# A change to a kernel

A Trainium2 kernel in Tile. Each change is traced through the code before it is run; then its result is given, and at the end why.

## The inputs

From the reference program:

~~~python
kernel_name = 'mk_hybrid_d2_jaxref_r8_1f246b'
~~~

The reference program's inputs, by name, type and shape:

~~~text
L0_attn_a_x: float32 [4, 1024, 128]
L0_attn_a_Wq: float32 [128, 1024]
L0_attn_a_Wk: float32 [128, 1024]
L0_attn_a_Wv: float32 [128, 1024]
L0_attn_a_Wo: float32 [1024, 128]
L0_attn_a_bo: float32 [128]
L0_attn_b_ln_w: float32 [128]
L0_attn_b_ln_b: float32 [128]
L0_attn_b_uv_w: float32 [640, 128]
L0_attn_b_uv_b: float32 [640]
L0_attn_b_gamma: float32 [2, 128]
L0_attn_b_beta: float32 [2, 128]
L0_attn_b_w: float32 [127]
L0_attn_b_o_w: float32 [128, 256]
L0_attn_b_o_b: float32 [128]
L0_ffn_Wr: float32 [128, 8]
L0_ffn_W1: float32 [8, 128, 512]
L0_ffn_b1: float32 [8, 512]
L0_ffn_W2: float32 [8, 512, 128]
L0_ffn_b2: float32 [8, 128]
L1_attn_a_ln_gamma: float32 [128]
L1_attn_a_ln_beta: float32 [128]
L1_attn_a_W_in: float32 [512, 128]
L1_attn_a_conv_w: float32 [256, 1, 4]
L1_attn_a_conv_b: float32 [256]
L1_attn_a_W_xproj: float32 [48, 256]
L1_attn_a_W_dt: float32 [256, 16]
L1_attn_a_b_dt: float32 [256]
L1_attn_a_A_log: float32 [256, 16]
L1_attn_a_D_param: float32 [256]
L1_attn_a_W_out: float32 [128, 256]
L1_attn_b_W_attn: float32 [128, 384]
L1_attn_b_b_attn: float32 [384]
L1_attn_b_W_proj: float32 [128, 128]
L1_attn_b_b_proj: float32 [128]
L1_ffn_w_gate: int32 [384, 128]
L1_ffn_w_up: int32 [384, 128]
L1_ffn_w_down: int32 [128, 384]
~~~

## The kernel

This version passes the check below. Parts that the changes do not touch are left out, as marked.

~~~python
import math
from contextlib import ExitStack
import numpy as np
import concourse.bass as bass
import concourse.tile as tile
from concourse import mybir
from concourse._compat import with_exitstack
from concourse.masks import make_identity
F32 = mybir.dt.float32
BF16 = mybir.dt.bfloat16
I32 = mybir.dt.int32
AF = mybir.ActivationFunctionType
ALU = mybir.AluOpType
AX = mybir.AxisListType
PSUM = bass.MemoryType.PSUM
DRAM = bass.MemoryType.DRAM
P = 128
B = 4
T = 1024
C = 128
NC = T // P
EPS = 1e-5
HEADS = 16
DH_A = 64
DH_B = 8
NEXP = 8
TOPK = 2
FF = 512
CAP = int(T / NEXP * 1.25)
# ... lines 30 to 33 left out
D_CONV = 4
DT_RANK = 16
HID = 384
MASKED = -3.0e38
SPAN = T - P
def _log1p():
    n = 10
    at = 0.5 + 0.5 * np.cos(np.pi * (np.arange(n) + 0.5) / n)
# ... lines 42 to 44 left out
class Kernel:
    def __init__(self, ctx: ExitStack, tc: tile.TileContext, ins: dict, out):
        self.tc, self.nc, self.ins, self.out = tc, tc.nc, ins, out
        nc = self.nc
        self.const = ctx.enter_context(tc.tile_pool(name="const", bufs=1))
        self.dram = ctx.enter_context(tc.tile_pool(name="dram", bufs=1, space=DRAM))
# ... lines 51 to 54 left out
        self.ident = self.const.tile([P, P], F32, name="ident")
# ... lines 56 to 59 left out
    def load(self, pool, name, shape=None, src=None, dtype=F32, engine=None):
        ap = self.ins[name] if src is None else src
        t = pool.tile(list(shape or ap.shape), dtype, name="w_" + name)
        (engine or self.nc.sync).dma_start(t, ap)
        return t
# ... lines 65 to 89 left out
    def transposed(self, psum, out, in_, weight=None, bias=None):
        nc = self.nc
        for h in range(2):
            pt = psum.tile([P, 512], F32, tag="pt", name="pt")
            for c in range(4):
                nc.tensor.transpose(pt[:, c * P : (c + 1) * P], in_[:, h * 4 + c, :], self.ident)
            dst = out[:, h * 512 : (h + 1) * 512]
            if weight is None:
                self.evacuate(dst, pt)
            else:
                nc.vector.tensor_scalar(dst, pt, weight, bias, ALU.mult, ALU.add)
    def order(self):
        last = []
        def pin(ins):
            if last:
                self.tc.add_manual_dep(
                    ins.ins, last[0].ins.name,
                    mybir.DependencyInfo(mybir.DependencyClass.NoSync, mybir.DependencyReason.DATA),
                    reason="order",
                )
            last[:] = [ins]
            return ins
        return pin
    def xb(self, b):
        return self.x[:, b * NC : (b + 1) * NC, :]
class AttentionA:
    Q = 2
    NQ = NC // 2
    NS = 3
# ... lines 119 to 128 left out
    def __call__(self):
        k, tc, nc = self.k, self.k.tc, self.k.nc
        wq, wk, wv, wo, bo = self.wq, self.wk, self.wv, self.wo, self.bo
        Q, NQ, NS, NP = self.Q, self.NQ, self.NS, HEADS // 2
        scale = 1.0 / math.sqrt(DH_A)
        with self.stack as ctx:
            one = ctx.enter_context(tc.tile_pool(name="a_one", bufs=1))
            sb = ctx.enter_context(tc.tile_pool(name="a_sb", bufs=2))
# ... lines 137 to 141 left out
            ident_b = one.tile([P, P], BF16, name="ident_b")
            make_identity(nc, ident_b)
            mask = one.tile([P, T], BF16, name="mask")
# ... lines 145 to 166 left out
                xl = one.tile([P, NC, C], F32, tag="xl", name="xl")
# ... lines 168 to 171 left out
                xts[b] = sb.tile([P, T], F32, tag="xt", name="xt")
# ... lines 173 to 188 left out
                def features(to, w, h):
                    half = slice(h * 512, (h + 1) * 512)
                    ps = ps_m.tile([P, 512], F32, tag="m", name="ps")
                    pe(nc.tensor.matmul(ps, w[:, cols], xts[b][:, half], start=True, stop=True))
                    if w is wq:
                        nc.scalar.mul(to[:, half], ps, scale)
                    else:
                        nc.vector.tensor_copy(to[:, half], ps)
                def values(h):
                    ps = ps_m.tile([P, 2, 2 * P], F32, tag="m", name="ps")
                    for c in range(2):
                        j = h * 2 + c
                        pe(nc.tensor.matmul(
                            ps[:, c, :], xts[b][:, j * P : (j + 1) * P], wv[:, g * P : (g + 2) * P],
                            start=True, stop=True,
                        ))
                    k.evacuate(both[:, h * 2 : h * 2 + 2, :], ps)
# ... lines 206 to 218 left out
                def product(h):
                    half = slice(h * 512, (h + 1) * 512)
                    ps = ps_m.tile([P, 512], F32, tag="m", name="ps")
                    pe(nc.tensor.matmul(ps, wo[:, g, :], ot[:, half], start=True, stop=True))
                    if g == 0:
                        nc.vector.tensor_copy(acc[:, half], ps)
                    else:
                        nc.vector.tensor_tensor(acc[:, half], ps, acc[:, half], ALU.add)
# ... lines 227 to 239 left out
                tops = sb.tile([P, 2, Q, 2], F32, tag="tops", name="tops", bufs=3)
# ... lines 241 to 271 left out
                        parts = sb.tile([P, NS, 2, Q], BF16, tag="parts", name="parts", bufs=4)
                        rest = sb.tile([P, 2, Q], F32, tag="rest", name="rest")
# ... lines 274 to 286 left out
            def ahead():
                while done[0] < done[1] + self.LEAD:
                    got = next(first, 0)
                    if got is None:
                        pieces.pop(0)[1]()
                    elif got:
                        done[0] += got
                    else:
                        break
            before, waiting = [], []
            def outputs(n, gq):
                p, parts = units.pop((n, gq))
                last = (gq + 1) * Q - 1
                for step in range(gq + 1):
                    products = []
                    for jb in (2 * step, 2 * step + 1):
# ... lines 303 to 309 left out
                        pt = sb.tile([P, 2, Q * P], F32, tag=f"pt{jb % 2}", name="pt")
# ... lines 311 to 321 left out
                    while waiting:
                        waiting.pop(0)()
# ... lines 324 to 329 left out
                    waiting.append(
# ... lines 331 to 337 left out
            def product(n, gq, o, products, last, at_end):
                for jb, lo, pt in products:
                    for h in range(2):
                        feats = slice(h * DH_A, (h + 1) * DH_A)
                        pe(nc.tensor.matmul(
                            o[feats, 0, lo:], pairs[n]["v"][:, jb, feats], pt[:, h, lo:],
                            start=jb == 0, stop=jb == last,
                        ))
                if at_end:
                    if gq == 0:
                        pairs[n]["o"] = sb.tile([P, T], F32, tag="ot", name="ot")
                    share = sb.tile([P, Q * P], F32, tag="share", name="share")
                    nc.scalar.copy(share, o[:, 1])
                    nc.vector.tensor_tensor(
                        pairs[n]["o"][:, gq * Q * P : (gq + 1) * Q * P], o[:, 0], share, ALU.mult
                    )
# ... lines 354 to 366 left out
            while waiting:
                while before:
                    before.pop(0)()
                waiting.pop(0)()
# ... lines 371 to 373 left out
class Mixture:
    def __init__(self, k: Kernel):
# ... lines 376 to 391 left out
        self.before = w.tile([P, P], F32, name="before")
        nc.gpsimd.memset(self.before, 1.0)
        nc.gpsimd.affine_select(
            out=self.before, in_=self.before, compare_op=ALU.is_gt, fill=0.0, base=0,
            pattern=[[1, P]], channel_multiplier=-1,
# ... lines 397 to 399 left out
    def __call__(self):
        k, tc, nc, ex = self.k, self.k.tc, self.k.nc, self
        NB = B * CAP
        with ExitStack() as ctx:
            one = ctx.enter_context(tc.tile_pool(name="m_one", bufs=1))
            sb = ctx.enter_context(tc.tile_pool(name="m_sb", bufs=2))
            dram = ctx.enter_context(tc.tile_pool(name="m_dram", bufs=1, space=DRAM))
            buf = one.tile([P, NEXP, B, CAP], F32, name="buf")
            rows = one.tile([P, B, NC, TOPK], I32, name="rows")
            share = one.tile([P, B, NC, TOPK], F32, name="share")
            y_rows = dram.tile([NEXP * NB, C], F32, name="y_rows")
            def route(b, xt, psum):
# ... lines 412 to 421 left out
                top = column("top8")
# ... lines 423 to 430 left out
                hot, prob, first = [], [], []
# ... lines 432 to 463 left out
                for n in range(TOPK):
                    mine = sb.tile(shape, F32, tag="mine", name="mine")
                    nc.vector.tensor_tensor(mine, hot[n], pos, ALU.mult)
                    at = column(f"at{n}")
# ... lines 468 to 499 left out
            with tc.tile_pool(name="m_psum", bufs=2, space=PSUM) as psum, tc.tile_pool(
                name="m_acc", bufs=1, space=PSUM
            ) as accs:
                for b in range(B):
                    xl = sb.tile([P, NC, C], F32, tag="xl", name="xl")
                    k.normalize(xl, k.xb(b))
                    xt = sb.tile([P, T], F32, tag="xt", name="xt")
                    k.transposed(psum, xt, xl)
                    dispatch(b, xl, route(b, xt, psum), accs)
            with tc.tile_pool(name="m_ph", bufs=4, space=PSUM) as ps_h, tc.tile_pool(
                name="m_py", bufs=4, space=PSUM
            ) as ps_y:
                half = NB // 2
                for e in range(NEXP):
                    src = buf[:, e, :, :].rearrange("p b s -> p (b s)")
                    hid = sb.tile([P, FF // P, NB], F32, tag="hid", name="hid")
                    for g in range(FF // P):
                        for h in range(2):
# ... lines 518 to 523 left out
                            bias = ex.b1[:, e * (FF // P) + g : e * (FF // P) + g + 1]
# ... lines 525 to 530 left out
                        ps = ps_y.tile([P, C], F32, tag="py", name="py")
# ... lines 532 to 540 left out
                for b in range(B):
                    for c in range(NC):
                        xc = k.x[:, b * NC + c, :]
                        for n in range(TOPK):
                            got = sb.tile([P, C], F32, tag="got", name="got", bufs=8)
# ... lines 546 to 552 left out
class GatedAttention:
    def __init__(self, k: Kernel):
        self.k, nc, w = k, k.nc, k.const
        self.bias = self.relative_bias()
# ... lines 557 to 563 left out
    def relative_bias(self):
# ... lines 565 to 568 left out
        with k.tc.tile_pool(name="rel", bufs=1) as pool:
            dram = k.dram.tile([P, pitch], F32, name="rel_rows")
# ... lines 571 to 578 left out
        bias = k.const.tile([P, T + SPAN], F32, name="rel_bias")
        nc.sync.dma_start(bias, bass.AP(dram.tensor, P - 1, [[pitch - 1, P], [1, T + SPAN]]))
        return bias
    def __call__(self):
        k, tc, nc = self.k, self.k.tc, self.k.nc
        uvw, uvb, uvb_v, ln, gb = self.uvw, self.uvb, self.uvb_v, self.ln, self.gb
        ow, ob, bias = self.ow, self.ob, self.bias
        with ExitStack() as ctx:
            one = ctx.enter_context(tc.tile_pool(name="g_one", bufs=1))
            cos, sin = k.load(one, "cosT"), k.load(one, "sinT")
            sb = ctx.enter_context(tc.tile_pool(name="g_sb", bufs=2))
            ps_t = ctx.enter_context(tc.tile_pool(name="g_pt", bufs=2, space=PSUM))
            ps_s = ctx.enter_context(tc.tile_pool(name="g_ps", bufs=2, space=PSUM))
# ... lines 592 to 594 left out
            scale = 1.0 / math.sqrt(128)
            def prepare(b):
                xl = sb.tile([P, NC, C], F32, tag="xl", name="xl")
# ... lines 598 to 604 left out
                xt = sb.tile([P, T], F32, tag="xt", name="xt")
                k.transposed(ps_t, xt, xn, ln[:, 0:1], ln[:, 1:2])
                ut = one.tile([P, NE, T], F32, tag="ut", name="ut")
                base = one.tile([P, T], F32, tag="base", name="base")
                for g in (0, 1, 4):
                    for h in range(2):
                        half = slice(h * 512, (h + 1) * 512)
                        ps = ps_t.tile([P, 512], F32, tag="pt", name="ps")
# ... lines 613 to 619 left out
                    ps = ps_t.tile([P, 2, E_GAU], F32, tag="pt", name="ps")
# ... lines 621 to 629 left out
                turned = []
# ... lines 631 to 642 left out
            def attend(b, ut, v, q, kk):
                gated = one.tile([P, NE, T], F32, tag="gated", name="gated")
                for h in range(2):
                    half = slice(h * 512, (h + 1) * 512)
                    acc = [ps_a.tile([P, 512], F32, tag=f"acc{e}", name="acc") for e in range(NE)]
                    waiting = None
                    def product(j, r, acc=acc):
                        for e in range(NE):
                            nc.tensor.matmul(
                                acc[e], v[:, j, e * P : (e + 1) * P], r, start=j == 0, stop=j == NC - 1
                            )
                    for j in range(NC):
                        ps = ps_s.tile([P, 512], F32, tag="s", name="ps")
                        nc.tensor.matmul(ps, kk[:, j * P : (j + 1) * P], q[:, half], start=True, stop=True)
                        r = sb.tile([P, 512], F32, tag="r", name="r", bufs=3)
                        y = h * 512 - j * P + SPAN
                        nc.vector.scalar_tensor_tensor(
                            r, ps, scale, bias[:, y : y + 512], ALU.mult, ALU.add
                        )
                        nc.scalar.activation(r, r, AF.Relu)
                        nc.scalar.activation(r, r, AF.Square)
                        if waiting is not None:
                            product(*waiting)
                        waiting = (j, r)
                    product(*waiting)
                    for e in range(NE):
                        nc.vector.tensor_tensor(gated[:, e, half], acc[e], ut[:, e, half], ALU.mult)
                for c in range(NC):
                    ps = ps_t.tile([P, 512], F32, tag="pt", name="ps")
                    for e in range(NE):
                        nc.tensor.matmul(
                            ps[:, :C], gated[:, e, c * P : (c + 1) * P], ow[:, e, :],
                            start=e == 0, stop=e == NE - 1,
                        )
                    xc = k.x[:, b * NC + c, :]
                    nc.vector.tensor_tensor(xc, ps[:, :C], xc, ALU.add)
            for b in range(B):
                attend(b, *prepare(b))
class StateSpace:
# ... lines 682 to 697 left out
    def with_taps(self, pool, psum):
        k, nc, NG = self.k, self.k.nc, self.NG
        out = pool.tile([P, D_CONV, D_INNER], F32, name="w_taps")
        for g in range(NG):
            cols = slice(g * P, (g + 1) * P)
            ps = psum.tile([P, T], F32, tag="pt", name="ps")
            nc.tensor.transpose(ps[:, :C], self.w_in[:, cols], k.ident)
            rows = pool.tile([P, D_CONV, C], F32, tag="tap_rows", name="tap_rows")
            for t in range(D_CONV):
                nc.vector.tensor_scalar(rows[:, t, :], ps[:, :C], self.per[:, g, t : t + 1], None, ALU.mult)
            ps = psum.tile([P, T], F32, tag="pt", name="ps")
# ... lines 709 to 714 left out
        e = tmp.tile([P, NC, C], F32, tag="xl", name="e").rearrange("p c d -> p (c d)")
        acc = tmp.tile([P, NC, C], F32, tag="xn", name="acc").rearrange("p c d -> p (c d)")
        nc.scalar.activation(e, ps, AF.Abs, bias=bias)
        nc.scalar.activation(out, ps, AF.Relu, bias=bias)
        nc.scalar.activation(e, e, AF.Exp, scale=-1.0)
# ... lines 720 to 726 left out
    def __call__(self):
        k, tc, nc, NG = self.k, self.k.tc, self.k.nc, self.NG
        per = self.per
        PAD = D_CONV - 1
        NPROJ = DT_RANK + 2 * D_STATE
        with ExitStack() as ctx:
            one = ctx.enter_context(tc.tile_pool(name="s_one", bufs=1))
            sb = ctx.enter_context(tc.tile_pool(name="s_sb", bufs=2))
            dram = ctx.enter_context(tc.tile_pool(name="s_dram", bufs=2, space=DRAM))
            ps_t = ctx.enter_context(tc.tile_pool(name="s_pt", bufs=1, space=PSUM))
            ps_h = ctx.enter_context(tc.tile_pool(name="s_ph", bufs=2, space=PSUM))
# ... lines 738 to 740 left out
            xt = one.tile([P, PAD + T], F32, name="xt")
            nc.gpsimd.memset(xt[:, :PAD], 0.0)
            ready = {}
            def prepare(b):
                xl = one.tile([P, NC, C], F32, tag="xl", name="xl")
# ... lines 746 to 751 left out
                ps = ps_t.tile([P, T], F32, tag="pt", name="ps")
# ... lines 753 to 761 left out
                    ps = ps_t.tile([P, T], F32, tag="pt", name="ps")
# ... lines 763 to 770 left out
                    ps = ps_t.tile([P, T], F32, tag="pt", name="ps")
# ... lines 772 to 779 left out
                ps = ps_t.tile([P, T], F32, tag="pt", name="ps")
                for half in HALVES:
                    for g in range(NG):
                        nc.tensor.matmul(
                            ps[:NPROJ, half], self.w_x[:, g, :], u[:, g, half], start=g == 0, stop=g == NG - 1
                        )
                nc.scalar.copy(proj, ps[:NPROJ, :])
                b_rows = dram.tile([D_STATE, T], F32, tag="b_rows", name="b_rows")
                nc.sync.dma_start(b_rows, proj[DT_RANK : DT_RANK + D_STATE, :])
                ps = ps_t.tile([P, NC, NPROJ], F32, tag="pt", name="ps")
                for c in range(NC):
                    nc.tensor.transpose(ps[:, c, :], proj[:, c * P : (c + 1) * P], k.ident[:NPROJ, :NPROJ])
                by_time = sb.tile([P, NC, D_STATE], F32, tag="by_time", name="by_time")
                nc.scalar.copy(by_time, ps[:, :, DT_RANK + D_STATE :])
# ... lines 794 to 796 left out
                yield
                for g in range(NG):
                    ps = ps_t.tile([P, T], F32, tag="pt", name="ps")
                    for half in HALVES:
                        nc.tensor.matmul(
                            ps[:, half], self.w_dt[:, g * P : (g + 1) * P], proj[:DT_RANK, half],
                            start=True, stop=True,
                        )
                    yield from self.softplus(delta[:, g, :], ps, per[:, g, D_CONV + 1 : D_CONV + 2], one)
                    nc.vector.tensor_tensor(du[:, g, :], delta[:, g, :], u[:, g, :], ALU.mult)
                    yield
            def scan(b, meanwhile):
                gate, u, b_rows, by_time, delta, du = ready.pop(b)
                acc = ps_y.tile([P, NC, D_INNER], F32, tag="y", name="acc")
                for n in range(D_STATE):
                    bs = sb.tile([P, T], F32, tag="bs", name="bs")
                    nc.sync.dma_start(bs, b_rows[n : n + 1, :].to_broadcast([P, T]))
                    states = []
                    for g in range(NG):
                        decay = sb.tile([P, T], F32, tag="decay", name="decay")
                        nc.scalar.activation(decay, delta[:, g, :], AF.Exp, scale=self.a[:, g, n : n + 1])
                        st = sb.tile([P, T], F32, tag="st", name="st", bufs=4)
                        nc.vector.tensor_tensor(st, du[:, g, :], bs, ALU.mult)
                        nc.vector.tensor_tensor_scan(st, decay, st, 0.0, ALU.mult, ALU.add)
                        states.append(st)
                    for c in range(0, NC, 2):
                        ps = ps_h.tile([P, 2, D_INNER], F32, tag="h", name="ps")
                        for m in range(2):
                            for g in range(NG):
                                nc.tensor.transpose(
                                    ps[:, m, g * P : (g + 1) * P], states[g][:, (c + m) * P : (c + m + 1) * P],
                                    k.ident,
# ... lines 829 to 832 left out
                        nc.tensor.matmul(
                            acc[:, c : c + 2, :].rearrange("p c d -> p (c d)"), k.ident,
                            hc.rearrange("p c d -> p (c d)"), start=n == 0, stop=n == D_STATE - 1,
                        )
                    next(meanwhile, None)
                for _ in meanwhile:
                    pass
                y_rows = one.tile([P, NC, D_INNER], F32, tag="y_rows", name="y_rows")
                for c in range(0, NC, 4):
                    nc.scalar.copy(y_rows[:, c : c + 4, :], acc[:, c : c + 4, :])
                for g in range(NG):
                    ps = ps_t.tile([P, T], F32, tag="pt", name="ps")
                    for c in range(NC):
                        nc.tensor.transpose(
                            ps[:, c * P : (c + 1) * P], y_rows[:, c, g * P : (g + 1) * P], k.ident
                        )
                    y = u[:, g, :]
                    nc.vector.scalar_tensor_tensor(
                        y, y, per[:, g, D_CONV + 2 : D_CONV + 3], ps, ALU.mult, ALU.add
                    )
                    nc.vector.tensor_tensor(y, y, gate[:, g, :], ALU.mult)
                ps = ps_t.tile([P, NC, C], F32, tag="pt", name="ps")
# ... lines 855 to 860 left out
                nc.vector.tensor_tensor(k.xb(b), ps, k.xb(b), ALU.add)
            for _ in prepare(0):
                pass
            for b in range(B):
                scan(b, prepare(b + 1) if b + 1 < B else iter(()))
class GatedFFN:
    def __init__(self, k: Kernel):
# ... lines 868 to 870 left out
        self.up = self.scaled("wuT", [P, HID], k.ins["wuT"])
        self.down = self.scaled("wdT", [P, NG, C], k.ins["wdT"].rearrange("(g p) c -> p g c", p=P))
    def scaled(self, name, shape, src):
        k = self.k
        with k.tc.tile_pool(name="int_" + name, bufs=1) as pool:
            whole = k.load(pool, name, shape, src, I32)
            t = k.const.tile(shape, F32, name="f_" + name)
            k.nc.vector.tensor_scalar(t, whole, float(np.float32(1.0 / 127.0)), None, ALU.mult)
        return t
    def __call__(self):
        k, tc, nc, NG = self.k, self.k.tc, self.k.nc, self.NG
        with ExitStack() as ctx:
            sb = ctx.enter_context(tc.tile_pool(name="f_sb", bufs=2))
            ps_t = ctx.enter_context(tc.tile_pool(name="f_pt", bufs=2, space=PSUM))
            ps_f = ctx.enter_context(tc.tile_pool(name="f_pf", bufs=2, space=PSUM))
            ps_o = ctx.enter_context(tc.tile_pool(name="f_po", bufs=2, space=PSUM))
            for b in range(B):
                xl = sb.tile([P, NC, C], F32, tag="xl", name="xl")
                k.normalize(xl, k.xb(b))
                xt = sb.tile([P, T], F32, tag="xt", name="xt")
                k.transposed(ps_t, xt, xl)
                for h in range(2):
                    half = slice(h * 512, (h + 1) * 512)
                    hid = sb.tile([P, NG, 512], F32, tag="hid", name="hid")
                    for g in range(NG):
                        cols = slice(g * P, (g + 1) * P)
                        pg = ps_f.tile([P, 512], F32, tag="gate", name="pg")
                        nc.tensor.matmul(pg, self.gate[:, cols], xt[:, half], start=True, stop=True)
                        pu = ps_f.tile([P, 512], F32, tag="up", name="pu")
                        nc.tensor.matmul(pu, self.up[:, cols], xt[:, half], start=True, stop=True)
                        nc.scalar.activation(hid[:, g, :], pg, AF.Silu)
                        nc.vector.tensor_tensor(hid[:, g, :], hid[:, g, :], pu, ALU.mult)
                    for c in range(4):
                        ps = ps_o.tile([P, C], F32, tag="o", name="ps")
                        for g in range(NG):
                            nc.tensor.matmul(
                                ps, hid[:, g, c * P : (c + 1) * P], self.down[:, g, :],
                                start=g == 0, stop=g == NG - 1,
                            )
                        xc = k.x[:, b * NC + h * 4 + c, :]
                        nc.vector.tensor_tensor(xc, ps, xc, ALU.add)
class AttentionB:
    G = 4
    NS = 3
    ROWS = NS * NS * DH_B
    FULL = ROWS + NS
    VW = 32
    NB = 3
    def __init__(self, k: Kernel):
        self.k, w = k, k.const
        self.wq_t = k.load(w, "WqbT")
        self.wk_t = k.load(w, "WkbT")
        self.wv = k.load(w, "Wvb")
        self.rot = k.load(w, "rot")
        self.b_qk = k.load(w, "bqk")
        self.b_v = k.broadcast_row(w, "bv", C)
        self.wp = k.load(w, "Wproj")
        self.bp = k.broadcast_row(w, "bproj", C)
    def __call__(self):
        k, tc, nc = self.k, self.k.tc, self.k.nc
        G, NS, ROWS, FULL, VW = self.G, self.NS, self.ROWS, self.FULL, self.VW
        NGR, NB, VS = HEADS // G, self.NB, DH_B + 1
        by_feature = "c (g a d) -> c g d a"
# ... lines 934 to 960 stand in the diff
                nc.vector.memset(k4[n][64:P], -1.0)
            vx = [one.tile([P, NC, HEADS * VS + VW - VS], F32, name=f"vx_{n}") for n in range(2)]
            for n in range(2):
                nc.gpsimd.memset(vx[n], 1.0)
            turned = []
            for n, src in enumerate((self.wq_t, self.wk_t)):
                ps = ps_t.tile([P, C], F32, tag="pt", name="ps")
                nc.tensor.matmul(ps, src, self.rot, start=True, stop=True)
                w = one.tile([P, C], F32, name=f"w_turned{n}")
                nc.vector.tensor_copy(
                    w.rearrange("c (g d a) -> c g d a", g=NGR, d=DH_B),
                    ps.rearrange(by_feature, g=NGR, d=DH_B),
                )
                turned.append(w)
            bias = one.tile([P, 2], F32, name="b_turned")
            ps = ps_t.tile([P, 2], F32, tag="pt", name="ps")
            rot = one.tile([P, C], F32, name="rot_by_feature")
            nc.vector.tensor_copy(
                rot.rearrange("c (g d a) -> c g d a", g=NGR, d=DH_B),
                self.rot.rearrange(by_feature, g=NGR, d=DH_B),
            )
# ... lines 982 to 1030 stand in the diff
                    bass.AP(parts[1].tensor, parts[1].offset + g * NS * part, [[0, NS], [G * T, NS * DH_B], [1, G * T]]),
                )
                for i in range(NS):
                    nc.gpsimd.dma_start(
                        q4[at % NB][i * NS * DH_B : (i + 1) * NS * DH_B],
                        bass.AP(
                            parts[0].tensor, parts[0].offset + (g * NS + i) * part,
                            [[0, NS], [G * T, DH_B], [1, G * T]],
                        ),
                    )
            def maxima(at):
                qq, kk = q4[at % NB], k4[at % NB]
                for hq in range(2):
                    tops = sb.tile([P, 2, G, 4], F32, tag="tops", name="tops")
                    for n in range(4):
# ... lines 1046 to 1172 stand in the diff
LOADS = [AttentionA, GatedAttention, GatedFFN, StateSpace, AttentionB, Mixture]
@with_exitstack
def kernel_body(ctx: ExitStack, tc: tile.TileContext, ins: dict, out: bass.AP):
    k = Kernel(ctx, tc, ins, out)
    made = {layer: layer(k) for layer in LOADS if layer in LAYERS}
    for layer in LAYERS:
        made[layer]()
    for b in range(B):
        tc.nc.sync.dma_start(
            out[b * T : (b + 1) * T, :].rearrange("(c p) d -> p c d", p=P), k.xb(b)
        )
def rope_tables():
    half = C // 2
    freq = (10000.0 ** (np.arange(half) / half)).astype(np.float32)
    angle = (freq[:, None] * np.arange(T, dtype=np.float32)[None, :]).astype(np.float64)
    cos, sin = np.cos(angle).astype(np.float32), np.sin(angle).astype(np.float32)
    return np.concatenate([cos, cos]), np.concatenate([-sin, sin])
def head_rotation():
    theta = np.float32(1.0) / np.float32(10000.0) ** (np.arange(0, DH_B, 2, dtype=np.float32) / DH_B)
    angle = np.arange(HEADS, dtype=np.float32)[:, None] * theta[None, :]
    cos, sin = np.cos(angle).reshape(-1), np.sin(angle).reshape(-1)
    even, odd = np.arange(0, C, 2), np.arange(1, C, 2)
    rot = np.zeros((C, C), np.float32)
    rot[even, even], rot[odd, even] = cos, -sin
    rot[odd, odd], rot[even, odd] = cos, sin
    return rot
def laid_out(i: dict) -> dict:
    f = np.ascontiguousarray
    cos, sin = rope_tables()
    return {
        "x": f(i["L0_attn_a_x"].reshape(B * T, C)),
# ... lines 1204 to 1244 left out
        "heads": np.repeat(np.eye(HEADS, dtype=np.float32), DH_B, axis=0),
# ... lines 1246 to 1253 left out
def build(arrays):
# ... lines 1255 to 1260 left out
    out = nc.dram_tensor("out_0_dram", (B * T, C), F32, kind="ExternalOutput").ap()
# ... lines 1262 to 1264 left out
def kernel(**inputs):
# ... lines 1266 to 1269 left out
    return r.results[0]["out_0_dram"].reshape(B, T, C)
~~~

## The check

Each version is built for the chip and then run in the instruction-level simulator with its race detector on. The run must end, and the outputs must be finite and agree with the reference within bounds. A version can fail by a data race, a semaphore race, a deadlock, NaN or inf, wrong values, a read of memory that it has not written, or a refusal by the build. The simulator fills memory that was never written with NaN and refuses most reads of bytes that still belong to an earlier tile. Tile gives a tile its slot at its first write; tiles of one tag take their slots in the order in which the code first writes them, while other ready work may be reordered; a deadlock over slots is found when the kernel is built. The race detector takes semaphore waits and drains, with what follows from them, as order. Queue order serves between TensorE's matmuls and transposes, except in the row-tile case below; on another engine it does not order a compute instruction's write after an earlier compute instruction's read, whatever the distance. It also counts as data races, when nothing orders them, two engines on one PSUM bank and 32-partition quadrant, reads included; two matmuls from different row tiles of one tiling mode into one bank and quadrant; and two Pool instructions in which different Q7 cores both read or both write the same 16 partitions, the cores being counted from each operand's start partition. A wait on an engine's compute instruction covers its earlier compute instructions. Most reads of SBUF or PSUM bytes last written under another tensor's name are refused, padding included.

## Change 1, to the kernel above

~~~diff
--- before.py
+++ after.py
@@ -934,27 +934,26 @@
         with ExitStack() as ctx:
             one = ctx.enter_context(tc.tile_pool(name="b_one", bufs=1))
             sb = ctx.enter_context(tc.tile_pool(name="b_sb", bufs=2))
+            dram = ctx.enter_context(tc.tile_pool(name="b_dram", bufs=4, space=DRAM))
             ps_s = ctx.enter_context(tc.tile_pool(name="b_ps", bufs=2, space=PSUM))
             ps_x = ctx.enter_context(tc.tile_pool(name="b_px", bufs=2, space=PSUM))
-            pe = k.order()
             ps_o = ctx.enter_context(tc.tile_pool(name="b_po", bufs=1, space=PSUM))
             ps_t = ctx.enter_context(tc.tile_pool(name="b_pt", bufs=1, space=PSUM))
+            pe = k.order()
             parts = [k.dram.tile([NGR, NS, DH_B, G, T], BF16, name=f"b_parts{m}") for m in range(2)]
             scale = 1.0 / math.sqrt(DH_B)
             ident_b = one.tile([P, P], BF16, name="ident_b")
             make_identity(nc, ident_b)
-            mask = one.tile([P, 512], BF16, name="mask")
-            nc.gpsimd.memset(mask, 0.0)
-            nc.gpsimd.affine_select(
-                out=mask[:, 512 - P :], in_=mask[:, 512 - P :], compare_op=ALU.is_ge, fill=MASKED, base=0,
-                pattern=[[-1, P]], channel_multiplier=1,
-            )
-            later = one.tile([P, P], BF16, name="later")
-            nc.gpsimd.memset(later, 0.0)
-            nc.gpsimd.affine_select(
-                out=later, in_=later, compare_op=ALU.is_ge, fill=MASKED, base=0, pattern=[[1, P]],
-                channel_multiplier=-1,
-            )
+            masks = []
+            for n, (step, up) in enumerate(((-1, 1), (1, -1))):
+                m = one.tile([P, P], BF16, name=f"mask{n}")
+                nc.gpsimd.memset(m, 0.0)
+                nc.gpsimd.affine_select(
+                    out=m, in_=m, compare_op=ALU.is_ge, fill=MASKED, base=0, pattern=[[step, P]],
+                    channel_multiplier=up,
+                )
+                masks.append(m)
+            by_query, by_key = masks
             q4 = [one.tile([P, G, T], BF16, name=f"q4_{n}") for n in range(NB)]
             k4 = [one.tile([P, G, T], BF16, name=f"k4_{n}") for n in range(NB)]
             for n in range(NB):
@@ -982,49 +981,57 @@
             nc.tensor.matmul(ps, rot, self.b_qk, start=True, stop=True)
             nc.vector.tensor_copy(bias, ps)
             outs = {}
+            pieces, later = [], []
             def prepare(b):
                 xl = one.tile([P, NC, C], F32, tag="xl", name="xl")
                 k.normalize(xl, k.xb(b))
-                xt = one.tile([P, T], F32, tag="xt", name="xt")
-                k.transposed(ps_t, xt, xl)
                 nc.gpsimd.tensor_tensor(
                     k.xb(b), k.xb(b), self.bp.unsqueeze(1).to_broadcast([P, NC, C]), ALU.add
                 )
-                for m, w in enumerate(turned):
-                    full = one.tile([P, T], F32, tag=f"full{m}", name="full")
+                xt = one.tile([P, T], F32, tag="xt", name="xt")
+                outs[b] = sb.tile([P, NC, C], F32, tag="o", name="o_all")
+                def across(h):
+                    ps = ps_t.tile([P, 512], F32, tag="pt", name="ps")
+                    for c in range(4):
+                        pe(nc.tensor.transpose(ps[:, c * P : (c + 1) * P], xl[:, h * 4 + c, :], k.ident))
+                    nc.scalar.copy(xt[:, h * 512 : (h + 1) * 512], ps)
+                def features(m, h, full):
+                    half = slice(h * 512, (h + 1) * 512)
+                    ps = ps_t.tile([P, 512], F32, tag="pt", name="ps")
+                    pe(nc.tensor.matmul(ps, turned[m], xt[:, half], start=True, stop=True))
+                    if m == 0:
+                        nc.vector.tensor_scalar(full[:, half], ps, bias[:, 0:1], scale, ALU.add, ALU.mult)
+                    else:
+                        nc.scalar.activation(full[:, half], ps, AF.Identity, bias=bias[:, 1:2])
+                    if h == 0:
+                        return
                     split = nc.gpsimd if m == 0 else nc.vector
-                    for h in range(2):
-                        half = slice(h * 512, (h + 1) * 512)
-                        ps = ps_t.tile([P, 512], F32, tag="pt", name="ps")
-                        nc.tensor.matmul(ps, w, xt[:, half], start=True, stop=True)
-                        if m == 0:
-                            nc.vector.tensor_scalar(full[:, half], ps, bias[:, 0:1], scale, ALU.add, ALU.mult)
-                        else:
-                            nc.scalar.activation(full[:, half], ps, AF.Identity, bias=bias[:, 1:2])
                     for i in range(NS):
                         part = sb.tile([P, T], BF16, tag=f"part{m}", name="part")
                         split.tensor_copy(part, full)
                         if i + 1 < NS:
                             split.tensor_tensor(full, full, part, ALU.subtract)
                         nc.sync.dma_start(parts[m][:, i].rearrange("g d a t -> g (d a) t"), part)
-                for h in range(2):
+                def values(h):
                     ps = ps_t.tile([P, 4, C], F32, tag="pt", name="ps")
                     for c in range(4):
                         j = h * 4 + c
-                        nc.tensor.matmul(
+                        pe(nc.tensor.matmul(
                             ps[:, c, :], xt[:, j * P : (j + 1) * P], self.wv, start=True, stop=True
-                        )
+                        ))
                     for c in range(4):
+                        to = vx[b % 2][:, h * 4 + c, : HEADS * VS].rearrange("p (n d) -> p n d", d=VS)
                         nc.vector.tensor_tensor(
-                            vx[b % 2][:, h * 4 + c, : HEADS * VS].rearrange("p (n d) -> p n d", d=VS)[:, :, :DH_B],
-                            ps[:, c, :].rearrange("p (n d) -> p n d", d=DH_B),
+                            to[:, :, :DH_B], ps[:, c, :].rearrange("p (n d) -> p n d", d=DH_B),
                             self.b_v.rearrange("p (n d) -> p n d", d=DH_B), ALU.add,
                         )
-                outs[b] = sb.tile([P, NC, C], F32, tag="o", name="o_all")
+                pieces.extend([lambda: across(0), lambda: across(1)])
+                for m in (1, 0):
+                    full = one.tile([P, T], F32, tag=f"full{m}", name="full")
+                    pieces.extend(lambda h=h, m=m, full=full: features(m, h, full) for h in range(2))
+                pieces.extend([lambda: values(0), lambda: values(1)])
             def load(at):
-                b, g = units[at]
-                if g == 0:
-                    prepare(b)
+                g = units[at][1]
                 part = DH_B * G * T
                 nc.gpsimd.dma_start(
                     k4[at % NB][:ROWS],
@@ -1046,127 +1053,157 @@
                         ib = hq * 4 + n
                         for half in range(hq + 1):
                             lo, hi = half * 512, min(half * 512 + 512, (ib + 1) * P)
-                            for a in range(G):
-                                s = ps_s.tile([P, 512], F32, tag="s", name="s")
-                                pe(nc.tensor.matmul(
-                                    s[:, : hi - lo], qq[:ROWS, a, ib * P : (ib + 1) * P], kk[:ROWS, a, lo:hi],
-                                    start=True, stop=True,
-                                ))
-                                top = tops[:, half, a, n : n + 1]
-                                if half < hq:
-                                    nc.vector.tensor_reduce(top, s, AX.X, ALU.max)
-                                else:
-                                    masked = sb.tile([P, 512], BF16, tag="masked", name="masked")
-                                    nc.vector.tensor_tensor_reduce(
-                                        masked[:, : hi - lo], s[:, : hi - lo], mask[:, 512 - hi + lo :], 1.0,
-                                        -3.4e38, ALU.add, ALU.max, top,
-                                    )
-                                yield (hi - lo) // P
-                    if hq:
-                        nc.vector.tensor_tensor(tops[:, 0], tops[:, 0], tops[:, 1], ALU.max)
-                    split = sb.tile([P, NS, G, 4], BF16, tag="split", name="split")
-                    rest = sb.tile([P, G, 4], F32, tag="rest", name="rest")
-                    nc.gpsimd.tensor_copy(split[:, 0], tops[:, 0])
-                    nc.gpsimd.tensor_tensor(rest, tops[:, 0], split[:, 0], ALU.subtract)
-                    nc.gpsimd.tensor_copy(split[:, 1], rest)
-                    nc.gpsimd.tensor_tensor(split[:, 2], rest, split[:, 1], ALU.subtract)
+                            for two in range(0, G, 2):
+                                s = ps_s.tile([P, 2, 512], F32, tag="s", name="s")
+                                for a in range(2):
+                                    pe(nc.tensor.matmul(
+                                        s[:, a, : hi - lo], qq[:ROWS, two + a, ib * P : (ib + 1) * P],
+                                        kk[:ROWS, two + a, lo:hi], start=True, stop=half < hq,
+                                    ))
+                                    if half == hq:
+                                        pe(nc.tensor.matmul(
+                                            s[:, a, hi - lo - P : hi - lo], ident_b, by_query,
+                                            start=False, stop=True,
+                                        ))
+                                nc.vector.tensor_reduce(
+                                    tops[:, half, two : two + 2, n], s[:, :, : hi - lo], AX.X, ALU.max
+                                )
+                                if n == 3 and half == hq and two + 2 == G:
+                                    subtracted(qq, tops, hq)
+                                yield 2 * (hi - lo) // P
+            def subtracted(qq, tops, hq):
+                if hq:
+                    nc.vector.tensor_tensor(tops[:, 0], tops[:, 0], tops[:, 1], ALU.max)
+                split = sb.tile([P, NS, G, 4], BF16, tag="split", name="split")
+                rest = sb.tile([P, G, 4], F32, tag="rest", name="rest")
+                nc.gpsimd.tensor_copy(split[:, 0], tops[:, 0])
+                nc.gpsimd.tensor_tensor(rest, tops[:, 0], split[:, 0], ALU.subtract)
+                nc.gpsimd.tensor_copy(split[:, 1], rest)
+                nc.gpsimd.tensor_tensor(split[:, 2], rest, split[:, 1], ALU.subtract)
+                def across():
                     ps = ps_t.tile([NS * G * 4, P], BF16, tag="pt", name="ps")
-                    nc.tensor.transpose(ps, split.rearrange("p s a n -> p (s a n)"), ident_b)
+                    pe(nc.tensor.transpose(ps, split.rearrange("p s a n -> p (s a n)"), ident_b))
                     rows = sb.tile([NS * G * 4, P], BF16, tag="rows", name="rows")
                     nc.vector.tensor_copy(rows, ps)
-                    for i in range(NS):
-                        for a in range(G):
-                            nc.sync.dma_start(
-                                qq[ROWS + i : ROWS + i + 1, a, hq * 512 : (hq + 1) * 512],
-                                rows[(i * G + a) * 4 : (i * G + a + 1) * 4],
-                            )
-            waiting = []
+                    there = dram.tile([NS * G * 4, P], BF16, tag="rows", name="rows_there")
+                    nc.sync.dma_start(there, rows)
+                    nc.sync.dma_start(
+                        qq[ROWS:FULL, :, hq * 512 : (hq + 1) * 512],
+                        there.rearrange("(s a n) t -> s a (n t)", s=NS, a=G),
+                    )
+                later.append(across)
+            waiting, stream, done = [], [], [0, 0]
+            def ahead(upto):
+                while stream and done[0] < upto:
+                    got = next(stream[0], None)
+                    if got is None:
+                        stream.pop()
+                    else:
+                        done[0] += got
             def attend(at):
                 b, g = units[at]
                 qq, kk = q4[at % NB], k4[at % NB]
+                def heads(p, jb, hq, lo, first):
+                    for a in range(first, first + 2):
+                        x = ps_x.tile([P, 512], F32, tag="x", name="x")
+                        pe(nc.tensor.matmul(
+                            x[:, lo:], kk[:FULL, a, jb * P : (jb + 1) * P],
+                            qq[:FULL, a, hq * 512 + lo : (hq + 1) * 512], start=True, stop=jb < hq * 4,
+                        ))
+                        if jb >= hq * 4:
+                            pe(nc.tensor.matmul(x[:, lo : lo + P], ident_b, by_key, start=False, stop=True))
+                        nc.scalar.activation(p[:, a, lo:], x[:, lo:], AF.Exp)
                 for hq in range(2):
-                    o = ps_o.tile([P, 512], F32, tag="o", name="o")
                     last = hq * 4 + 3
+                    o = None
                     for jb in range(last + 1):
+                        pieces[:0], later[:] = later, []
                         lo = max(0, jb * P - hq * 512)
+                        w = (512 - lo) // P
                         p = sb.tile([P, G, 512], F32, tag="p", name="p")
-                        for two in range(0, G, 2):
-                            x = ps_x.tile([P, 2, 512], F32, tag="x", name="x")
-                            for a in range(2):
-                                pe(nc.tensor.matmul(
-                                    x[:, a, lo:], kk[:FULL, two + a, jb * P : (jb + 1) * P],
-                                    qq[:FULL, two + a, hq * 512 + lo : (hq + 1) * 512],
-                                    start=True, stop=jb < hq * 4,
-                                ))
-                                if jb >= hq * 4:
-                                    pe(nc.tensor.matmul(
-                                        x[:, a, lo : lo + P], ident_b, later, start=False, stop=True
-                                    ))
-                            nc.scalar.activation(p[:, two : two + 2, lo:], x[:, :, lo:], AF.Exp)
-                            yield (512 - lo) // P
+                        heads(p, jb, hq, lo, 0)
+                        ahead(done[1] + 2 * w)
                         while waiting:
                             waiting.pop()()
-                            yield (512 - lo) // P * 2
+                        if o is None:
+                            o = ps_o.tile([P, 512], F32, tag="o", name="o")
+                        heads(p, jb, hq, lo, 2)
+                        if pieces:
+                            pieces.pop(0)()
+                        done[1] += 4 * w
+                        ahead(done[1])
                         waiting.append(
-                            lambda b=b, g=g, hq=hq, o=o, jb=jb, last=last, lo=lo, p=p: values(b, g, hq, o, jb, last, lo, p)
+                            lambda hq=hq, o=o, jb=jb, last=last, lo=lo, p=p: values(b, g, hq, o, jb, last, lo, p)
                         )
             def values(b, g, hq, o, jb, last, lo, p):
                 for a in range(G):
+                    first = (g * G + a) * VS
                     pe(nc.tensor.matmul(
-                        o[a * VW : (a + 1) * VW, lo:], vx[b % 2][:, jb, (g * G + a) * VS : (g * G + a) * VS + VW], p[:, a, lo:],
+                        o[a * VW : (a + 1) * VW, lo:], vx[b % 2][:, jb, first : first + VW], p[:, a, lo:],
                         start=jb == 0, stop=jb == last,
                     ))
                 if jb < last:
                     return
                 turned_o = sb.tile([P, 512], F32, tag="turned_o", name="turned_o")
                 nc.scalar.copy(turned_o, o)
-                ps = ps_t.tile([P, 4, G, VW], F32, tag="pt", name="ps")
-                for c in range(4):
-                    nc.tensor.transpose(
-                        ps[:, c].rearrange("p a v -> p (a v)"), turned_o[:, c * P : (c + 1) * P], k.ident
+                def across():
+                    ps = ps_t.tile([P, 4, G, VW], F32, tag="pt", name="ps")
+                    for c in range(4):
+                        pe(nc.tensor.transpose(
+                            ps[:, c].rearrange("p a v -> p (a v)"), turned_o[:, c * P : (c + 1) * P], k.ident
+                        ))
+                    r = sb.tile([P, 4, G], F32, tag="r", name="r")
+                    nc.vector.reciprocal(r, ps[:, :, :, DH_B])
+                    feats = slice(g * G * DH_B, (g + 1) * G * DH_B)
+                    nc.vector.tensor_tensor(
+                        outs[b][:, hq * 4 : hq * 4 + 4, feats].rearrange("p c (a d) -> p c a d", d=DH_B),
+                        ps[:, :, :, :DH_B], r.unsqueeze(3).to_broadcast([P, 4, G, DH_B]), ALU.mult,
                     )
-                r = sb.tile([P, 4, G], F32, tag="r", name="r")
-                nc.vector.reciprocal(r, ps[:, :, :, DH_B])
-                feats = slice(g * G * DH_B, (g + 1) * G * DH_B)
-                nc.vector.tensor_tensor(
-                    outs[b][:, hq * 4 : hq * 4 + 4, feats].rearrange("p c (a d) -> p c a d", d=DH_B),
-                    ps[:, :, :, :DH_B], r.unsqueeze(3).to_broadcast([P, 4, G, DH_B]), ALU.mult,
-                )
-                if g == NGR - 1 and hq == 1:
-                    finish(b)
+                    if g == NGR - 1 and hq == 1:
+                        finish(b)
+                later.append(across)
             def finish(b):
-                ot = one.tile([P, T], F32, tag="xt", name="ot")
-                k.transposed(ps_t, ot, outs.pop(b))
-                for h in range(2):
+                ot = one.tile([P, T], F32, tag="ot", name="ot")
+                o_all = outs.pop(b)
+                def across(h):
+                    ps = ps_t.tile([P, 512], F32, tag="pt", name="ps")
+                    for c in range(4):
+                        pe(nc.tensor.transpose(ps[:, c * P : (c + 1) * P], o_all[:, h * 4 + c, :], k.ident))
+                    nc.scalar.copy(ot[:, h * 512 : (h + 1) * 512], ps)
+                def product(h):
                     ps = ps_t.tile([P, 4, C], F32, tag="pt", name="ps")
                     for c in range(4):
                         at = (h * 4 + c) * P
-                        nc.tensor.matmul(ps[:, c, :], ot[:, at : at + P], self.wp, start=True, stop=True)
+                        pe(nc.tensor.matmul(ps[:, c, :], ot[:, at : at + P], self.wp, start=True, stop=True))
                     xc = k.x[:, b * NC + h * 4 : b * NC + h * 4 + 4, :]
                     nc.vector.tensor_tensor(xc, ps, xc, ALU.add)
+                pieces.extend([lambda: across(0), lambda: across(1), lambda: product(0), lambda: product(1)])
+            def rest():
+                while pieces or later:
+                    pieces[:0], later[:] = later, []
+                    pieces.pop(0)()
             units = [(b, g) for b in range(B) for g in range(NGR)]
-            load(0)
-            load(1)
-            load(2)
-            for _ in maxima(0):
-                pass
-            for at in range(len(units)):
-                streams = [attend(at)]
+            prepare(0)
+            rest()
+            for at in range(NB):
+                load(at)
+            stream.append(maxima(0))
+            ahead(4 * 36)
+            done[:] = [0, 0]
+            rest()
+            for at, (b, g) in enumerate(units):
+                if g == 0 and b + 1 < B:
+                    prepare(b + 1)
                 if at + 1 < len(units):
-                    streams.append(maxima(at + 1))
-                done = [0] * len(streams)
-                live = list(range(len(streams)))
-                while live:
-                    n = min(live, key=lambda n: done[n])
-                    got = next(streams[n], None)
-                    if got is None:
-                        live.remove(n)
-                    else:
-                        done[n] += got
+                    stream.append(maxima(at + 1))
+                attend(at)
+                ahead(1 << 30)
+                done[:] = [0, 0]
                 if at + NB < len(units):
                     load(at + NB)
             while waiting:
                 waiting.pop()()
+            rest()
 LAYERS = [
     AttentionA, Mixture, GatedAttention, Mixture, StateSpace, GatedFFN, AttentionB, GatedFFN,
 ]
~~~

### Trace

1. Hunks in order.
 - Setup: new DRAM pool `b_dram` (bufs=4); `pe = k.order()` moves below the pools; `mask` and `later` become `by_query` and `by_key`, both [128,128] BF16; the name `later` becomes a list.
 - Prepare: work becomes closures in `pieces`; `outs[b]` is allocated earlier; `load` no longer calls `prepare`.
 - Maxima: `s` grows to [P,2,512]; masking moves to a matmul; `subtracted` defers a transpose and a DRAM round trip into rows 72 to 74 of `q4`.
 - Attend: `x` shrinks to [P,512]; `attend` stops being a generator; `ahead`, `stream` and `done` pace the maxima.
 - Values, finish, driver: deferred closures, `rest()`, and a new main loop.

2. Do the PSUM banks fit? `s` is 2 x 512 x 4 = 4096 bytes, two banks, times 2 = 4. `x` is one bank times 2 = 2. `o` and `pt` take one each. The total is 8 of 8. Each `s[:, a, ...]` matmul stays inside one bank.

3. Is the mask matmul right? `ident_b` as stationary gives `by_query` itself, which is 0 where q - k >= 0 and MASKED elsewhere. It lands on the last 128 columns, `hi - lo - P : hi - lo`, which are the diagonal block. The first matmul has `start=True` on that bank and the second `start=False`, so it adds, as the Trainium skill's accumulation flags state. `by_key` is the transpose of that and lands on `lo : lo + P` with keys on partitions. Values near -3.0e38 stay finite, and the diagonal entry keeps each maximum small. The two halves `a` are in different banks, so neither `start` clears the other. VectorE reads `s` as its one PSUM input, and the output `tops[:, half, two : two + 2, n]` is [P,2]. All legal.

4. Is the DRAM round trip laid out right? `split` flattens to (s a n) = 48 columns, and its transpose is [48,128]. `there.rearrange("(s a n) t -> s a (n t)")` gives [3,4,512], equal to `qq[72:75, :, 512 wide]`. The shape holds. DMAs that read what another DMA wrote need a completion wait; Tile derives it from the shared tile `there`.

5. Who writes rows 72 to 74 of each `q4`? `load` writes `q4[...][i * 24 : (i + 1) * 24]` for i = 0, 1, 2, so rows 0 to 71. The memset in the `for n in range(NB)` loop covers only `k4[n][64:P]`. The printed lines hold no other `q4` write except the DMA in `subtracted`'s `across`. So each unit needs its `maxima` to run before `attend` reads `qq[:FULL]`, FULL = 75.

6. How does `ahead` retire a generator? Count a `maxima`'s yields, `2 * (hi - lo) // P`. For hq=0, n=0..3 gives 2,2,4,4,6,6,8,8 = 40. For hq=1, half 0 is 8,8 for each of four n = 64, and half 1 is 40. The total is 40 + 64 + 40 = 144.

7. First trip: `stream.append(maxima(0))`, then `ahead(4 * 36)`, which is 144. The loop condition is `stream and done[0] < upto`. After the last yield `done[0]` is 144, so the loop ends. `next` is not called again, and the generator, although it has no work left, stays in `stream`. `subtracted` was called before that last yield, so both deferred transposes of unit 0 exist and `rest()` emits them. Unit 0 is complete, with `stream == [m0]`.

8. Then at = 0: `stream.append(maxima(1))` makes `[m0, m1]`. In `attend(0)`, hq=0, jb=0, w=4, `ahead(done[1] + 2 * w)` is `ahead(8)` with `done[0]` = 0. `next(stream[0], None)` on m0 gives None. The branch runs `stream.pop()`, which removes the last element, m1, not element 0. The loop goes round: `[m0]`, None again, `pop()` empties the list. So `maxima(1)` never issues one instruction.

9. Does anything rebuild it? `ahead(1 << 30)` finds an empty stream. At at = 1 the loop appends `maxima(2)` only, for `q4[2]`. Then `attend(1)` takes `q4[1 % 3]`, and its first matmul reads `qq[:FULL, a, 0:512]`, rows 0 to 74. Rows 72 to 74 of `q4[1]` have no writer under that name up to that point. From at = 1 on the stream holds one generator, which `ahead(1 << 30)` drains and pops correctly, so only unit 1 loses its maxima. The read is on every schedule.

10. What does that read meet? `b_one` opens after six other layers have released their pools, so those bytes may hold an earlier tile's data, which is refused; if they were never written they hold NaN. Either is a read of memory without a valid write. The exact addresses are not known from the printed lines.

11. Remaining place: `parts`. `parts` has no batch axis and one copy. At at = 0, `prepare(1)` queues eight pieces. `attend(0)` has 4 + 8 = 12 pops and only a few deferred transposes compete, so all four `features` pieces run there and overwrite `parts[0]` and `parts[1]` with batch 1. Only units 0, 1, 2 are loaded by then; `load(3)` comes after `attend(0)` and is batch 0, group 3. It would read batch 1's rows. Tile orders the DMAs, so this is no race but wrong values, later than step 9.

12. Slots: does a pinned PE order block on them? `p` has 2 slots: while p(jb) is written only p(jb-1) waits in `waiting`, and p(jb-2)'s matmuls are already emitted. The single `o` slot is first written in jb=1, after the previous `o` was copied by `nc.scalar.copy(turned_o, o)`, emitted in jb=0. Each `pt` tile is written and read within one piece. `split` and `rows` hold at most two live tiles, at the start, with 2 slots. No cycle shows.

13. `vx` reuse: batch b+1 shares `vx` with b-1, whose last product leaves `waiting` in unit 4b at jb=0, before the `values` pieces pop. That closes.

14. Weighing: two certain faults exist. The first met is in unit 1: the pop of the wrong element drops `maxima(1)`, and the score matmul reads rows 72 to 74 of `q4[1]` unwritten. NaN is the alternative label if the simulator lets that read through. The overwritten `parts` would give wrong values from unit 3 on. The forecast is a failure by reading memory that was not written.

Verdict before the run: it reads memory that it has not written, or goes out of bounds (chance of passing: 3 in 100).

### Result

The version read memory that it had not written, or went out of bounds.

~~~text
RuntimeError: Attempt to read data for sbuf tensor q4_1_20660 (id: 2975) accessed memory that's potentially conflicting with
  - xt_20406 (line 890, id: 2961)
~~~

## Trying a fix

Steps 8 to 10 found it: the refused `q4_1` holds rows 72 to 74 that the dropped `maxima(1)` never wrote, over bytes of `xt_20406`. The retired generator must leave from the front. Step 11's `parts` overwrite needs `prepare(b + 1)` one unit later, after `load(4b + 3)`.

~~~diff
--- before.py
+++ after.py
@@ -1098,5 +1098,5 @@
                     got = next(stream[0], None)
                     if got is None:
-                        stream.pop()
+                        stream.pop(0)
                     else:
                         done[0] += got
@@ -1193,5 +1193,5 @@
             rest()
             for at, (b, g) in enumerate(units):
-                if g == 0 and b + 1 < B:
+                if g == 1 and b + 1 < B:
                     prepare(b + 1)
                 if at + 1 < len(units):
~~~

`pop(0)` removes only the spent generator, so every unit gets its maxima. With `g == 1`, group 3 is loaded before `parts` is overwritten. The next batch's group 0 is loaded after `attend(4b + 1)`: its 12 pops cover eight prepared pieces and at most four deferred ones, so all four `features` pieces come first. Batch b-1 no longer uses its `vx` by then. A second fault hidden behind the first, such as a race, remains the risk. Chance of passing: 85 in 100.

The patched version passed the check.

The pass confirms the two edits together; the second was not tested alone, and the patched version was not run on a chip. The patch cures both faults: `maxima(1)` runs, and `load(3)` comes before batch 1 overwrites `parts`. It gives up unit g = 0 as a place for the next batch's pieces, so all four `features` pieces must be emitted within `attend(4b + 1)`. The other place to mend is `parts`, with its single copy.

## Why change 1 failed

The deciding rule, that most reads of bytes still belonging to an earlier tile are refused, a matmul's operand here, comes from the check. In the earlier kernel each unit had its own `streams` list, and `live.remove(n)` dropped the index of the one that had just been advanced and had finished. `parts` was protected by `load`, which called `prepare` only for group 0, after the earlier batch's four groups were loaded.

A chip would be harmed as well: by the code, the subtracted maxima of unit 1 are never computed, so stale bytes would enter its scores (not run).

The trace in hindsight. Steps 6 to 9 decided it: the count of 144, the generator left in `stream`, the wrong element popped, and the missing rows of `q4[1]`. Recounted, they hold.

The result settles step 10's doubt: the bytes belonged to an earlier `xt`. Step 11's second fault is real in the code: `load(3)`, batch 0, follows the overwrite of `parts` by batch 1, and the same happens to units 7 and 11. No run shows it, because the read stopped first. Step 5 rested on printed lines only.

To carry over. When generators wait in a shared list and the driver stops on a work count, check whether the finished one is still in the list when the next is appended, and that the removal takes the element that was advanced. When work is moved earlier, check also that a buffer with one copy has had its last read before the moved work overwrites it.
